# A change to a kernel

A Trainium2 kernel in raw Bass. Each change is traced through the code before it is run; then its result is given, and at the end why.

## The inputs

From the reference program:

~~~python
kernel_name = 'mk_hybrid_d1_jaxref_r8_fc9cd8'
~~~

The reference program's inputs, by name, type and shape:

~~~text
L0_attn_a_x: float32 [1, 1024, 256]
L0_attn_a_wq: float32 [2048, 256]
L0_attn_a_wk: float32 [512, 256]
L0_attn_a_wv: float32 [512, 256]
L0_attn_a_wo: float32 [256, 2048]
L0_attn_b_in_proj_w: float32 [1156, 256]
L0_attn_b_conv_w: float32 [640, 4]
L0_attn_b_conv_b: float32 [640]
L0_attn_b_dt_bias: float32 [4]
L0_attn_b_A_log: float32 [4]
L0_attn_b_D: float32 [4]
L0_attn_b_norm_w: float32 [512]
L0_attn_b_out_proj_w: float32 [256, 512]
L0_ffn_gate_w: float32 [8, 256]
L0_ffn_w_up: float32 [704, 256]
L0_ffn_w_gate: float32 [704, 256]
L0_ffn_w_down: float32 [256, 704]
L0_ffn_up_A: float32 [8, 16, 256]
L0_ffn_up_B: float32 [8, 704, 16]
L0_ffn_gate_A: float32 [8, 16, 256]
L0_ffn_gate_B: float32 [8, 704, 16]
L0_ffn_down_A: float32 [8, 16, 704]
L0_ffn_down_B: float32 [8, 256, 16]
~~~

## The kernel

This version passes the check below. Parts that the changes do not touch are left out, as marked.

~~~python
from contextlib import ExitStack
import numpy as np
import concourse.bass as bass
from concourse import mybir
F32 = mybir.dt.float32
F32R = mybir.dt.float32r
BF16 = mybir.dt.bfloat16
U16 = mybir.dt.uint16
U32 = mybir.dt.uint32
ALU = mybir.AluOpType
ACT = mybir.ActivationFunctionType
AX = mybir.AxisListType
P = 128
T = 1024
NT = T // P
# ... lines 16 to 19 left out
HI, LO = 0, 1
TERMS = ((HI, HI), (HI, LO), (LO, HI))
LN_EPS = 1e-5
MASKED = -1e30
HEADS, KV, HD = 16, 4, 128
GROUP = HEADS // KV
# ... lines 26 to 28 left out
NKEY = SINK + KWIN
# ... lines 30 to 38 left out
EXPERTS, RANK, HID = 8, 16, 704
# ... lines 40 to 42 left out
ALPHA = 2.0
SLOTS = 2
INNER, NH, STATE, CONV = 512, 4, 64, 4
CB = 6
INP_COLS = INNER + INNER + 2 * P
C_ID, C_AFTER, C_UPTO, C_ONES = (P * i for i in range(4))
B_ID, B_ECOL, B_M0 = 0, P, 2 * P
B_M1 = B_M0 + GROUP * P
B_MS = B_M1 + GROUP * NKEY
B_END = B_MS + NH * P
PR_CW, PR_CB, PR_NW, PR_D, PR_DTB, PR_AL, PR_GW = 0, 24, 30, 34, 38, 42, 46
# ... lines 54 to 65 left out
M_END = M_OUT + NH * D
M_CUTS = [0, 2 * KB * P, 6 * KB * P, M_OUT, M_END]
def build(nc, ins, out, phases=4):
    ctx = ExitStack()
    with ctx:
# ... lines 71 to 78 left out
        def at(name, shape, dt, offset):
            return nc.alloc_sbuf_tensor_at(name, shape, dt, offset=offset)
# ... lines 81 to 83 left out
        cb_bits = keep("const_bf16_bits", [P, B_END], U16)
        cb = cb_bits[:, :].bitcast(BF16)
# ... lines 86 to 98 left out
        A_W = -(-(A_K + KV * KTL * 4) // 32) * 32
        A_Q = A_W + 32768
# ... lines 101 to 104 left out
        assert END <= 229344, END
        ident = cf[:, C_ID:C_ID + P]
        identb = cb[:, B_ID:B_ID + P]
        ones = cf[:, C_ONES:C_ONES + P]
        PS = ctx.enter_context(nc.psum_tensor("psum", [P, 8, 512], F32))
        def bank(i):
            return PS[:, i, :]
# ... lines 112 to 120 left out
        def spread(ap, n):
            return ap.rearrange("p (a o) -> p a o", o=1).broadcast_to([ap.shape[0], ap.shape[1], n])
        def repeat(ap, n):
            return ap.rearrange("p (o a) -> p o a", o=1).broadcast_to([ap.shape[0], n, ap.shape[1]])
# ... lines 125 to 130 left out
        def layer_norm(x_ready, xt_free, banks, banks_free):
# ... lines 132 to 153 left out
            def norm_dve(e, h):
                xt_free(e, h)
                need(e, "rstd", h + 1)
                for t in range(HT * h, HT * h + HT):
                    e.tensor_scalar(xn(t), x[:, t, :], mv[:, t, 0:1], rstd[:, t:t + 1],
                                    ALU.subtract, ALU.mult).then_inc(LN["xn"], 1)
# ... lines 160 to 167 left out
            def hi_act(e, h):
                need(e, "tr", h + 1)
                for k in range(KB):
                    e.activation(xT[:, HI, k, HALF * h:HALF * h + HALF], bank(banks[h][k]),
                                 ACT.Copy).then_inc(LN["hi"], 1)
            def lo_dve(e, h):
                for k in range(KB):
                    need(e, "hi", 2 * h + k + 1)
                    seg = slice(HALF * h, HALF * h + HALF)
                    e.tensor_tensor(xT[:, LO, k, seg], bank(banks[h][k]), f32(xT[:, HI, k, seg]),
                                    ALU.subtract).then_inc(LN["lo"], 1)
# ... lines 179 to 188 left out
        def attention():
# ... lines 190 to 192 left out
            raw = at("w_raw", [P, 4, 1024], F32, A_W + 16384)
# ... lines 194 to 233 left out
            assert len(y_tile) == KV * NT
# ... lines 235 to 250 left out
            def sync(e):
                for n, name in enumerate(loads):
# ... lines 253 to 257 left out
                    e.dma_start(raw[:, n % 4, :], src).then_inc(s_raw[n % 4], 16)
            def w_hi(e, n):
                e.wait_ge(s_raw[n % 4], 16 * (n // 4 + 1))
                weight_free(e, n)
                e.activation(part(n, HI), raw[:, n % 4, :], ACT.Copy).then_inc(s_wh, 1)
            def w_lo(e, n):
                e.wait_ge(s_wh, n + 1)
                e.tensor_tensor(part(n, LO), raw[:, n % 4, :], f32(part(n, HI)), ALU.subtract).then_inc(s_wl, 1)
            def win(ap3, n):
                return bass.AP(ap3.tensor, ap3.offset + W0, [ap3.ap[0], (QT_LEN, n), (1, KWIN)])
            def gather(e, copy, which, k):
                src = xT[:, which, k, :]
                copy(xg_hl[:, which, k, :, SINK:NKEY], f32(win(src, NJ - 1)))
                return copy(xg_hl[:, which, k, :, 0:SINK], f32(repeat(xT[:, which, k, 0:SINK], NJ - 1)))
            def pe(e):
# ... lines 273 to 312 left out
                def scores(u):
# ... lines 314 to 322 left out
                    mask = cb[:, B_M0:B_M0 + GROUP * P] if j == 0 else cb[:, B_M1:B_M1 + GROUP * NKEY]
                    e.matmul(dst, identb[:, 0:qn], mask, start=True, stop=True)
                    for h in range(GROUP):
                        m = e.matmul(dst[:, h * nk:(h + 1) * nk], qT[:, h, Q0[j]:Q0[j] + qn],
                                     kT[:, g, KOFF[j]:KOFF[j] + nk], start=False, stop=True,
                                     skip_group_check=True)
# ... lines 329 to 378 left out
            def act(e):
                w_hi(e, 0)
                w_hi(e, 1)
                w_hi(e, 2)
# ... lines 383 to 386 left out
                for k in range(KB):
                    gather(e, lambda o, i: e.activation(o, i, ACT.Copy), HI, k).then_inc(s_xg, 1)
                def q_evac(n):
# ... lines 390 to 395 left out
                    e.activation(qT[:, h, HALF * half:HALF * half + HALF], bank(6), ACT.Copy,
                                 scale=float(HD) ** -0.5).then_inc(s_qt, 1)
                for j in range(NJ):
                    e.wait_ge(s_v, j + 1)
                    e.activation(v_hl[0:NK[j], HI, j, :], bank(4 + j % 2)[0:NK[j], :], ACT.Copy).then_inc(s_vhi, 1)
                    if j < 2 * GROUP:
                        q_evac(j)
                w_hi(e, 3)
                e.wait_ge(s_par, 16)
                e.wait_ge(s_cf, 16)
                e.activation(gw_hl[:, GW_PARTS:], cf[:, 0:GW_PAD - GW_PARTS], ACT.Copy, scale=0.0)
                e.activation(gw_hl[:, 0:GW_PARTS // 2], par[:, PR_GW:PR_END], ACT.Copy).then_inc(s_gwh, 1)
# ... lines 408 to 420 left out
                def pT_hi(u):
# ... lines 422 to 425 left out
                    e.activation(pT_hl[0:nk, u % 2, HI, 0:n], bank(2 + u % 2)[0:nk, 0:n], ACT.Copy).then_inc(s_phi, 1)
                def oT_hi(u):
# ... lines 428 to 431 left out
                    e.activation(oT_hl[:, HI, :, Q0[j]:Q0[j] + QN[j]],
                                 bank(4 + u % 2)[:, 0:GROUP * QN[j]].rearrange("p (h q) -> p h q", h=GROUP),
                                 ACT.Copy).then_inc(s_ohi, 1)
                for i in range(STEPS):
# ... lines 436 to 443 left out
                    if i in w_step:
                        w_hi(e, w_step[i])
                    if i == NU + 2:
                        early(phase, "hi0", e)
            def dve(e):
# ... lines 449 to 458 left out
                for k in range(KB):
                    gather(e, e.tensor_copy, LO, k).then_inc(s_xg, 1)
                for g in range(KV):
# ... lines 462 to 470 left out
                    e.tensor_copy(tiles[:, :, 0:SINK], repeat(keys[:, 0:SINK], NJ - 1)).then_inc(s_kev, 1)
                for j in range(NJ):
                    e.wait_ge(s_vhi, j + 1)
                    e.tensor_tensor(v_hl[0:NK[j], LO, j, :], bank(4 + j % 2)[0:NK[j], :],
                                    f32(v_hl[0:NK[j], HI, j, :]), ALU.subtract).then_inc(s_vlo, 1)
                e.wait_ge(s_gwh, 1)
                e.tensor_tensor(gw_hl[:, GW_PARTS // 2:GW_PARTS], par[:, PR_GW:PR_END], f32(gw_hl[:, 0:GW_PARTS // 2]),
                                ALU.subtract).then_inc(s_gwl, 1)
                def row_max(u):
# ... lines 480 to 484 left out
                    e.tensor_reduce(NEGM[0:qn, u % 4, :],
                                    bank(u % 2)[0:qn, 0:GROUP * nk].rearrange("p (h k) -> p h k", h=GROUP),
                                    AX.X, ALU.max, negate=True).then_inc(s_max, 1)
# ... lines 488 to 495 left out
                def pT_lo(u):
                    n, nk = GROUP * QN[units[u][1]], NK[units[u][1]]
                    e.wait_ge(s_phi, u + 1)
                    e.tensor_tensor(pT_hl[0:nk, u % 2, LO, 0:n], bank(2 + u % 2)[0:nk, 0:n],
                                    f32(pT_hl[0:nk, u % 2, HI, 0:n]), ALU.subtract).then_inc(s_plo, 1)
                def oT_lo(u):
# ... lines 502 to 504 left out
                    e.tensor_tensor(oT_hl[:, LO, :, seg],
                                    bank(4 + u % 2)[:, 0:GROUP * QN[j]].rearrange("p (h q) -> p h q", h=GROUP),
                                    f32(oT_hl[:, HI, :, seg]), ALU.subtract).then_inc(s_olo, 1)
# ... lines 508 to 512 left out
                for i in range(STEPS):
# ... lines 514 to 525 left out
                    for step, stage in ((NU, "veps0"), (NU + 1, "norm0"), (NU + 2, "lo0"), (NU + 3, "logits_copy0"),
                                        (NU + 4, "split0"), (NU + 4, "top0")):
                        if i == step:
                            early(phase, stage, e)
            def pool(e):
# ... lines 531 to 537 left out
                for i in range(NU + 1):
                    if i >= 1:
# ... lines 540 to 543 left out
                        e.tensor_tensor(p3, p3, spread(RDEN[0:qn, u % 4, :], nk), ALU.mult).then_inc(s_nrm, 1)
# ... lines 545 to 568 left out
        assert A_V + 2 * F_END * 4 <= A_W and A_W + F_END * 4 <= A_Q
        F_EVENTS = dict(lg=2, lgt=2, lgr=2, lgc=2, m8=NT, ix=NT, ixf=2, hot=4, mt=1, mtT=1, gm=1, dg=1, nm=1, nmc=1, ex=SLOTS, sum=1,
                        rs=1, wt=1, wb=4, wbc=4, u=4, uhi=4, ulo=4, mk=4, mk0=2, mk1=4, um_dve=4, um_pool=12,
                        dd0=4, dd=2, dh=2, dl=2, y=2, add=4)
        F_EVENTS |= {n: 2 * HB for n in "a b d sil0 sil1 t0 t1 ch0 ch1 mix mxh mxl".split()} | dict(chh=4 * HB, chl=4 * HB)
        FS = {n: sem(f"ffn_{n}") for n in F_EVENTS}
        def ffn(tag, first, before):
# ... lines 576 to 581 left out
            assert U_CH + 24576 <= 229344
# ... lines 583 to 617 left out
            def w_hi(e, n):
                e.wait_ge(s_fraw[n], 16)
                e.activation(w_hl[:, HI, piece(n)], f_raw[:, piece(n)], ACT.Copy).then_inc(s_fwh, 1)
            def w_lo(e, n):
                e.wait_ge(s_fwh, n + 1)
                e.tensor_tensor(w_hl[:, LO, piece(n)], f_raw[:, piece(n)], f32(w_hl[:, HI, piece(n)]),
                                ALU.subtract).then_inc(s_fwl_dve if n in F_LO_DVE else s_fwl_pool, 1)
# ... lines 625 to 651 left out
            def top(e, h):
# ... lines 653 to 662 left out
                if h:
                    e.tensor_reduce(MT, m8[:, :, 0:2].rearrange("p t k -> p k t"), AX.X, ALU.max).then_inc(FS["mt"], 1)
# ... lines 665 to 678 left out
            def masks(e, h):
                need(e, "ulo", 2 * h + 2)
                need(e, "hot", 2 * h + 2)
                for s in range(SLOTS):
                    for t in range(HT):
                        m = e.matmul(bank(4 + s)[:, t * P:(t + 1) * P], hot[:, s, HT * h + t, :], identb,
# ... lines 685 to 699 left out
            def base_lora(e, i):
# ... lines 701 to 705 left out
                for which in range(2):
                    m = three(e, bank(2 * which + i % 2), lambda w: blk(w, b, (FB_UPB, FB_GTB)[which]),
                              lambda w: um_hl[:, h, 0, which, w, :], False, True, skip_group_check=True)
                m.then_inc(FS["a"], 1)
            def pe(e):
                def second(i):
# ... lines 712 to 715 left out
                    for which in range(2):
                        m = three(e, bank(2 * which + i % 2), lambda w: blk(w, b, (FB_UPB, FB_GTB)[which]),
                                  lambda w: um_hl[:, h, 1, which, w, :], False, True, skip_group_check=True)
# ... lines 719 to 730 left out
                e.matmul(bank(7)[:, P:P + 2], ones[0:2, :], DG, start=True, stop=True).then_inc(FS["nm"], 1)
                lora_a(e, 1, (1,))
                need(e, "ex", SLOTS)
                e.matmul(bank(7)[:, P + 2:P + 4], ones, SUM, start=True, stop=True).then_inc(FS["sum"], 1)
                masks(e, 1)
                need(e, "wt", 1)
# ... lines 737 to 748 left out
                def down(i):
# ... lines 750 to 755 left out
                    for t in range(HT):
                        three(e, bank(4 + t // 2)[:, (t % 2) * D:(t % 2 + 1) * D],
                              lambda w: mix_hl[:, i % 2, w, t * P:(t + 1) * P],
                              lambda w: blk(w, b, FB_DN, D),
                              b == 0 and t % 2 == 0, False, skip_group_check=True)
# ... lines 761 to 764 left out
                def lora_down(h):
                    weights(e, [NPIECE - 1])
                    need(e, "dl", h + 1)
                    for t in range(HT):
                        m = three(e, bank(4 + t // 2)[:, (t % 2) * D:(t % 2 + 1) * D],
                                  lambda w: d_hl[:, w, t * P:(t + 1) * P], lambda w: w_hl[:, w, F_DB:F_DB + D],
                                  False, True, skip_group_check=True)
# ... lines 772 to 786 left out
            def act(e):
                def split(*pieces):
                    if first:
                        for n in pieces:
                            w_hi(e, n)
                def a_hi(h, parts=(0, 1)):
                    for which in parts:
                        need(e, "u", 2 * h + which + 1)
                        e.activation(us_hl[:, h, which, HI, :], bank(4 + which), ACT.Copy,
                                     scale=ALPHA).then_inc(FS["uhi"], 1)
                def mask0(h):
                    need(e, "mk", 2 * h + 1)
                    e.activation(mT[:, 0, half(h)], bank(4), ACT.Copy).then_inc(FS["mk0"], 1)
# ... lines 800 to 813 left out
                def silu(i, s):
                    need(e, "ab"[s], i + 1)
                    if i >= 1:
                        need(e, f"t{s}", i)
                    e.activation(sil[:, s, :], bank(i % 2), ACT.Silu).then_inc(FS[f"sil{s}"], 1)
# ... lines 819 to 822 left out
                for h in range(2):
                    silu(0, h)
                    for s in range(SLOTS):
                        need(e, "wb", 2 * h + s + 1)
                        e.activation(wb[:, s, half(h)], bank(wb_bank(h, s)), ACT.Copy).then_inc(FS["wbc"], 1)
                def hi_parts(i):
                    if i >= 2:
                        need(e, "d", i - 1)
                    for s in range(SLOTS):
                        need(e, f"ch{s}", i + 1)
                        e.activation(ch_hl[:, i % 2, s, HI, :], ch[:, i % 2, s, :], ACT.Copy).then_inc(FS["chh"], 1)
                    need(e, "mix", i + 1)
                    e.activation(mix_hl[:, i % 2, HI, :], mix[:, i % 2, :], ACT.Copy).then_inc(FS["mxh"], 1)
                def lora_hi(h):
# ... lines 837 to 839 left out
                    e.activation(d_hl[:, HI, :], dd[:, 2, :], ACT.Copy).then_inc(FS["dh"], 1)
                for i in range(N + 1):
                    if i == HB + 2:
                        lora_hi(0)
                    if 1 <= i < N:
                        silu(i, 0)
                    if i >= 2:
                        silu(i - 1, 1)
# ... lines 848 to 853 left out
            def dve(e):
# ... lines 855 to 858 left out
                def one_hot(h):
                    need(e, "ixf", h + 1)
                    seg = slice(HT * h, HT * h + HT)
                    for s in range(SLOTS):
                        e.tensor_tensor(hot[:, s, seg, :], repeat(cb[:, B_ECOL:B_ECOL + P], HT),
                                        spread(idxf[:, seg, s], P), ALU.is_equal).then_inc(FS["hot"], 1)
                def a_lo(h):
                    for which in range(2):
                        need(e, "uhi", 2 * h + which + 1)
                        e.scalar_tensor_tensor(out=us_hl[:, h, which, LO, :], in0=bank(4 + which), scalar=ALPHA,
                                               in1=f32(us_hl[:, h, which, HI, :]), op0=ALU.mult,
                                               op1=ALU.subtract).then_inc(FS["ulo"], 1)
                def mask1(h):
# ... lines 872 to 874 left out
                    e.tensor_tensor(mT[:, 2, half(h)], bank(5), mT[:, 0, half(h)], ALU.subtract).then_inc(FS["mk1"], 1)
                def gated(i, s):
# ... lines 877 to 879 left out
                    e.tensor_tensor(tt[:, s, :], bank(2 + i % 2), sil[:, s, :], ALU.mult).then_inc(FS[f"t{s}"], 1)
# ... lines 881 to 889 left out
                for which in range(2):
                    for w in (HI, LO):
                        e.tensor_tensor(um_hl[:, 0, 0, which, w, :], f32(us_hl[:, 0, which, w, :]),
                                        mT[:, 0, half(0)], ALU.mult).then_inc(FS["um_dve"], 1)
                top(e, 1)
                need(e, "mtT", 1)
                e.tensor_reduce(GM, bank(7)[0:2, 0:P], AX.X, ALU.max, negate=True).then_inc(FS["gm"], 1)
                need(e, "gm", 1)
                e.tensor_scalar(DG, ident[0:2, 0:2], GM, None, ALU.mult).then_inc(FS["dg"], 1)
# ... lines 899 to 905 left out
                e.tensor_tensor(WT, EX, spread(RS, NT), ALU.mult).then_inc(FS["wt"], 1)
# ... lines 907 to 910 left out
                def slot(i, s):
# ... lines 912 to 920 left out
                    e.tensor_tensor(ch[:, i % 2, s, :], tt[:, s, :], wb[:, s, half(h)], ALU.mult).then_inc(FS[f"ch{s}"], 1)
                def lo_parts(i):
                    for s in range(SLOTS):
                        need(e, "chh", 2 * i + s + 1)
                        e.tensor_tensor(ch_hl[:, i % 2, s, LO, :], ch[:, i % 2, s, :], f32(ch_hl[:, i % 2, s, HI, :]),
                                        ALU.subtract).then_inc(FS["chl"], 1)
                    need(e, "mxh", i + 1)
                    e.tensor_tensor(mix_hl[:, i % 2, LO, :], mix[:, i % 2, :], f32(mix_hl[:, i % 2, HI, :]),
                                    ALU.subtract).then_inc(FS["mxl"], 1)
                def lora_mask(h):
# ... lines 931 to 934 left out
                    for s in range(SLOTS):
                        e.scalar_tensor_tensor(out=dd[:, s, :], in0=bank(6 + s), scalar=ALPHA, in1=mT[:, s, half(h)],
                                               op0=ALU.mult, op1=ALU.mult).then_inc(FS["dd0"], 1)
# ... lines 938 to 940 left out
                    e.tensor_tensor(d_hl[:, LO, :], dd[:, 2, :], f32(d_hl[:, HI, :]), ALU.subtract).then_inc(FS["dl"], 1)
# ... lines 942 to 966 left out
            def pool(e):
# ... lines 968 to 971 left out
                def masked(h, s):
                    for which in range(2):
                        for w in (HI, LO):
                            e.tensor_tensor(um_hl[:, h, s, which, w, :], f32(us_hl[:, h, which, w, :]),
                                            mT[:, (0, 2)[s], half(h)], ALU.mult).then_inc(FS["um_pool"], 1)
# ... lines 977 to 1000 left out
            phase.update(early_stages(ln))
            phase.update(sync=sync, pe=pe, act=act, dve=dve, pool=pool, split0=split0,
                         logits0=lambda e: logits(e, 0), logits_copy0=lambda e: logits_copy(e, 0),
                         logits_tr0=lambda e: logits_tr(e, 0), top0=lambda e: top(e, 0),
                         lora_a0=lambda e: lora_a(e, 0), base_x0=lambda e: base_x(e, 0),
                         x_ready=lambda e, t: need(e, "add", t // 2 + 1),
                         xt_free=lambda e, h: need(e, "a", HB * (h + 1)),
                         free=lambda e: need(e, "add", 4),
                         banks_free=lambda e: need(e, "t1", N - 1),
                         um0_done=lambda e: need(e, "b", HB), loop_done=lambda e: need(e, "d", N))
            return phase
        def mixer(before):
            wm_hl = at("ssd_w_hl", [P, 2, M_END], F32R, A_W)
            w0_hl = at("ssd_w0_hl", [P, 2, M_CUTS[1]], F32R, A_Q + 47104)
            m_raw = at("ssd_w_raw", [P, M_END], F32, A_Q)
            GAP = A_V + 2 * F_END * 4
            XR = T + CONV - 1
            xr = [at(f"conv_in{n}", [P, XR], F32, o) for n, o in enumerate((GAP, A_Q + 4 * M_END))]
            sd = at("ssd_small", [P, 13 * 32], F32, GAP + 4128)
            assert GAP + 4128 + 13 * 128 <= A_W
            Z0 = A_Q + 4 * M_END + 4128
            zs = at("silu_z", [P, NH, T], F32, Z0)
            xs = at("xs", [P, NH, T], F32, Z0 + 16384)
            xsD = at("xs_D", [P, NH, T], F32, Z0 + 32768)
# ... lines 1025 to 1046 stand in the diff
                            lambda e, h: before["banks_free"](e) if h == 0 else before["free"](e))
# ... lines 1048 to 1053 stand in the diff
            after_copy = {}
            for n in range(2 * NB):
                former = [m for m in range(n) if IN_BANK[m] == IN_BANK[n]]
                after_copy[n] = former[-1] + 1 if former else 0
            PIECE_OF = [0, 0, 1, 1, 1, 1, 2, 2, 2, 2]
            def piece(n):
                return slice(M_CUTS[n], M_CUTS[n + 1])
            def w_part(n, which):
                return w0_hl[:, which, :] if n == 0 else wm_hl[:, which, piece(n)]
            def w_hi(e, n):
                e.wait_ge(S["raw"], 16 * 4)
                e.activation(w_part(n, HI), m_raw[:, piece(n)], ACT.Copy).then_inc(S["wh"], 1)
            def w_lo(e, n):
                e.wait_ge(S["wh"], n + 1)
                e.tensor_tensor(w_part(n, LO), m_raw[:, piece(n)], f32(w_part(n, HI)),
                                ALU.subtract).then_inc(S[f"wl{n}"], 1)
            def in_proj(e, n):
                b, h = order[n]
                w_of = w0_hl if b < 2 else wm_hl
                e.wait_ge(S[f"wl{PIECE_OF[b]}"], 1)
                e.wait_ge(S["ipx"], after_copy[n])
                for k in range(KB):
                    o = M_IN + (b * KB + k) * P
                    m = three(e, bank(IN_BANK[n]), lambda w: w_of[:, w, o:o + P], lambda w: xT[:, w, k, half(h)],
                              k == 0, k == KB - 1)
                m.then_inc(S["ip"], 1)
            def in_proj0(e):
                ln["ready"](e, 0)
                for n in range(2):
                    in_proj(e, n)
            def half(h):
                return slice(HALF * h, HALF * h + HALF)
            def tile(c):
                return slice(P * c, P * c + P)
            def sync(e):
                before["um0_done"](e)
                for n in range(4):
                    e.dma_start(m_raw[:, piece(n)], ins["ssd"][:, piece(n)]).then_inc(S["raw"], 16)
            def pe(e):
                ln["tr"](e, 1)
                ln["ready"](e, 1)
                in_proj(e, 2)
                in_proj(e, 3)
                before["free"](e)
                e.wait_ge(S["ipx"], 3)
                for t in range(NT):
                    m = e.transpose(bank(7)[:, t * NH:(t + 1) * NH],
                                    xr[1][0:NH, CONV - 1 + t * P:CONV - 1 + (t + 1) * P], ident[0:NH, 0:NH])
                m.then_inc(S["dt"], 1)
                for n in range(4, 2 * NB):
# ... lines 1104 to 1121 stand in the diff
                        m = e.transpose(bank(3)[:, tile(h)], xs[:, h, tile(c)], ident)
                    m.then_inc(S["xt"], 1)
                def outputs(c):
                    e.wait_ge(S["ce"], c + 1)
# ... lines 1126 to 1133 stand in the diff
                            m = e.matmul(bank(4)[:, tile(h)], st[c % 2][0:STATE, h, :], ce[c % 2][0:STATE, h, :],
                                         start=False, stop=True)
                    m.then_inc(S["Y"], 1)
                    if c < NT - 1:
                        e.wait_ge(S["xdd"], c + 1)
                        e.wait_ge(S["bt"], c + 1)
                        e.matmul(bank(5)[0:STATE, :], btok[:, c % 2, :], xdd[c % 2].rearrange("p h l -> p (h l)"),
                                 start=True, stop=True).then_inc(S["St"], 1)
                def project(c):
                    if c == 0:
                        e.wait_ge(S["wl3"], 1)
                    if c >= 2:
                        e.wait_ge(S["fin"], c - 1)
                    if c == 1:
                        e.wait_ge(S["dt_dve"], 1)
                    e.wait_ge(S["g2"], c + 1)
                    for h in range(NH):
                        m = e.matmul(bank(6 + c % 2)[:, D:D + 1], g2[c % 2][:, h, :], ones[:, 0:1], start=h == 0,
                                     stop=h == NH - 1)
                    m.then_inc(S["ss"], 1)
                    e.wait_ge(S["glo"], c + 1)
                    for h in range(NH):
                        o = M_OUT + h * D
                        m = three(e, bank(6 + c % 2)[:, 0:D], lambda w: (g_hi, g_lo)[w][:, h, :],
                                  lambda w: wm_hl[:, w, o:o + D], h == 0, h == NH - 1)
                    m.then_inc(S["O"], 1)
                for i in range(NT + 2):
                    if i < NT:
                        decays(i)
                    if 1 <= i <= NT:
                        outputs(i - 1)
                    if i == NT:
                        early(phase, "tr0", e)
                    if i == NT + 1:
                        for stage in ("logits0", "lora_a0", "logits_tr0", "base_x0"):
                            early(phase, stage, e)
                    if i >= 2:
                        project(i - 2)
# ... lines 1172 to 1177 stand in the diff
                    b, h = order[n]
                    e.wait_ge(S["ip"], n + 1)
                    if h == 0 and b >= 2:
                        if b == 3:
                            e.wait_ge(S["dt"], 1)
                        else:
                            e.wait_ge(S["cv"], CONV * (CONVS.index(b - 2) + 1))
                    e.activation(xr[b % 2][:, CONV - 1 + HALF * h:CONV - 1 + HALF * h + HALF], bank(IN_BANK[n]),
                                 ACT.Copy).then_inc(S["ipx"], 1)
                def silu_z(n):
                    b, h = order[n]
                    e.wait_ge(S["ip"], n + 1)
                    e.wait_ge(S["sl"], 2)
                    e.activation(zs[:, b - CB, half(h)], bank(IN_BANK[n]), ACT.Silu).then_inc(S["ipx"], 1)
                def silu(b):
                    e.wait_ge(S["cv"], CONV * (CONVS.index(b) + 1))
                    if b == 0:
                        for n, rows in enumerate((slice(STATE, P), slice(0, STATE))):
                            e.activation(bcT[0:STATE, n, :], cb_pre[rows, :], ACT.Silu).then_inc(S["sl"], 1)
                        return
                    e.activation(dst(b), dst(b), ACT.Silu).then_inc(S["sl"], 1)
                    e.wait_ge(S["sl"], b + 1)
                    e.activation(xsD[:, b - 2, :], dst(b), ACT.Copy,
                                 scale=par[:, PR_D + b - 2:PR_D + b - 1]).then_inc(S["xd"], 1)
                for n in range(4):
                    conv_in(n)
                e.activation(AN, par[:, PR_AL:PR_AL + NH], ACT.Exp).then_inc(S["dt_act"], 1)
                e.wait_ge(S["dt_dve"], 2)
                e.activation(E1, AV, ACT.Exp, scale=-1.0).then_inc(S["dt_act"], 1)
                for n in range(4, 8):
                    conv_in(n)
# ... lines 1209 to 1225 stand in the diff
                        e.wait_ge(S["de"], c + 1)
                        if c >= 2:
                            e.wait_ge(S["xdd"], c - 1)
                            e.wait_ge(S["ce"], c - 1)
                            e.wait_ge(S["st1"], c - 2)
                        e.activation(Lm[c % 2].rearrange("p h l -> p (h l)"), bank(0), ACT.Exp).then_inc(S["L"], 1)
                        e.activation(ecs[c % 2][0:STATE].rearrange("p h l -> p (h l)"), bank(1)[0:STATE, :],
                                     ACT.Exp).then_inc(S["L"], 1)
                        e.wait_ge(S["G"], c + 1)
# ... lines 1235 to 1240 stand in the diff
                        c = i - 1
                        e.wait_ge(S["g"], c + 1)
# ... lines 1243 to 1248 stand in the diff
                w_lo(e, 1)
                ln["norm"](e, 1)
                ln["lo"](e, 1)
                e.wait_ge(S["raw"], 16 * 4)
                for h in range(NH):
                    o = M_OUT + h * D
                    e.tensor_scalar(m_raw[:, o:o + D], m_raw[:, o:o + D], par[:, PR_NW + h:PR_NW + h + 1], None,
                                    ALU.mult).then_inc(S["nw"], 1)
                w_lo(e, 2)
                def conv(b):
                    k0 = CONV * CONVS.index(b)
                    tap = lambda k: par[:, PR_CW + CONV * b + k:PR_CW + CONV * b + k + 1]
                    e.wait_ge(S["ipx"], order.index((b, 1)) + 1)
                    e.tensor_scalar(dst(b), xr[b % 2][:, CONV - 1:XR], tap(CONV - 1),
                                    par[:, PR_CB + b:PR_CB + b + 1], ALU.mult, ALU.add).then_inc(S["cv"], 1)
                    for k in range(CONV - 1):
                        e.wait_ge(S["cv"], k0 + k + 1)
                        e.scalar_tensor_tensor(out=dst(b), in0=xr[b % 2][:, k:k + T], scalar=tap(k), in1=dst(b),
                                               op0=ALU.mult, op1=ALU.add).then_inc(S["cv"], 1)
                e.wait_ge(S["pad"], 1)
                t3 = lambda a: a.rearrange("p (t h) -> p t h", h=NH)
                done = [0]
                def step(i):
                    i.then_inc(S["dt_dve"], 1)
                    done[0] += 1
                    e.wait_ge(S["dt_dve"], done[0])
                e.wait_ge(S["dt"], 1)
                step(e.tensor_tensor(t3(V), t3(bank(7)[:, 0:NT * NH]), repeat(par[:, PR_DTB:PR_DTB + NH], NT), ALU.add))
                step(e.scalar_tensor_tensor(out=AV, in0=V, scalar=-1.0, in1=V, op0=ALU.mult, op1=ALU.max))
                step(e.tensor_scalar(RL, V, 0.0, None, ALU.max))
                conv(0)
                e.wait_ge(S["dt_act"], 2)
                step(e.tensor_scalar(U1, E1, 1.0, None, ALU.add))
                step(e.tensor_scalar(D1, U1, -1.0, None, ALU.add))
                step(e.tensor_scalar(Z1, D1, 0.0, None, ALU.is_equal))
                step(e.tensor_tensor(N1, D1, Z1, ALU.add))
                step(e.reciprocal(R1, N1))
                step(e.tensor_tensor(SP, R1, E1, ALU.mult))
                step(e.tensor_scalar(AN, AN, -1.0, None, ALU.mult))
                conv(2)
                e.wait_ge(S["dt_act"], 3)
                step(e.tensor_tensor(N1, L1, Z1, ALU.add))
# ... lines 1291 to 1296 stand in the diff
                    if c == 0:
                        e.wait_ge(S["ip"], 2 * NB)
                        for n in range(4):
# ... lines 1300 to 1306 stand in the diff
                    if i == NT:
                        early(phase, "norm0", e)
                    c = i
# ... lines 1310 to 1321 stand in the diff
                        e.tensor_tensor(ce[c % 2][0:STATE], ecs[c % 2][0:STATE], repeat(bcT[0:STATE, 1, tile(c)], NH),
                                        ALU.mult).then_inc(S["ce"], 1)
                    if 1 <= i <= NT:
                        c = i - 1
                        new = st[(c + 1) % 2][0:STATE]
                        if c < NT - 1:
                            if c:
                                e.tensor_tensor(st_t[0:STATE], st[c % 2][0:STATE],
                                                ecs[c % 2][0:STATE, :, P - 1:P].broadcast_to([STATE, NH, P]),
                                                ALU.mult).then_inc(S["st1"], 1)
                                e.wait_ge(S["st1"], c)
                            e.wait_ge(S["St"], c + 1)
                            add = bank(5)[0:STATE, :].rearrange("p (h l) -> p h l", h=NH)
                            if c:
                                e.wait_ge(S["Y"], c)
                                e.tensor_tensor(new, add, st_t[0:STATE], ALU.add).then_inc(S["st"], 1)
                            else:
                                e.tensor_copy(new, add).then_inc(S["st"], 1)
                        e.wait_ge(S["Y"], c + 1)
                        if c >= 2:
                            e.wait_ge(S["glo"], c - 1)
                            e.wait_ge(S["g2"], c - 1)
                        e.wait_ge(S["xd"], NH)
                        e.tensor_tensor(gy[c % 2], bank(4).rearrange("p (h l) -> p h l", h=NH), xsD[:, :, tile(c)],
# ... lines 1346 to 1348 left out
                        e.wait_ge(S["ghi"], c + 1)
                        e.tensor_tensor(g_lo, gy[c % 2], f32(g_hi), ALU.subtract).then_inc(S["glo"], 1)
                    if i >= 3:
                        c = i - 3
                        e.wait_ge(S["ri"], c + 1)
                        e.scalar_tensor_tensor(out=x[:, c, :], in0=bank(6 + c % 2)[:, 0:D], scalar=RI[:, c:c + 1],
                                               in1=x[:, c, :], op0=ALU.mult, op1=ALU.add).then_inc(S["fin"], 1)
                        early(phase, "stats", e, c)
                        if c == HT - 1:
                            early(phase, "veps0", e)
                    if 2 <= i < NT + 2:
                        c = i - 2
                        e.wait_ge(S["O"], c + 1)
                        e.tensor_scalar(VE[:, c:c + 1], bank(6 + c % 2)[:, D:D + 1], 1.0 / INNER, 1e-5, ALU.mult,
                                        ALU.add).then_inc(S["ve"], 1)
                    if i == NT:
                        early(phase, "logits_copy0", e)
                    if i == NT + 1:
                        early(phase, "top0", e)
            def pool(e):
                before["free"](e)
                for n in range(2):
                    i = e.memset(xr[n][:, 0:CONV - 1], 0.0)
# ... lines 1372 to 1378 stand in the diff
                    if c < NT - 1:
                        e.wait_ge(S["X"], c + 1)
                        e.wait_ge(S["L"], 2 * c + 2)
                        if c >= 2:
                            e.wait_ge(S["St"], c - 1)
                        e.tensor_tensor(xdd[c % 2], xd[c % 2], Lm[c % 2][:, :, P - 1:P].broadcast_to([P, NH, P]),
                                        ALU.mult).then_inc(S["xdd"], 1)
                    if 1 <= i <= NT:
# ... lines 1387 to 1396 stand in the diff
                        e.tensor_tensor(RI[:, c:c + 1], VE[:, c:c + 1], minus_half[:, 0:1], ALU.pow).then_inc(S["ri"], 1)
            def banks_free(e):
                e.wait_ge(S["L"], 2 * NT)
                e.wait_ge(S["st"], NT - 1)
            def banks_free2(e):
                e.wait_ge(S["wt"], NT)
                e.wait_ge(S["bt"], NT)
                e.wait_ge(S["y"], NT)
            phase.update(early_stages(ln))
            phase.update(w_hi0=lambda e: w_hi(e, 0), w_lo0=lambda e: w_lo(e, 0), in_proj0=in_proj0)
            phase.update(sync=sync, pe=pe, act=act, dve=dve, pool=pool, spare=5, banks_free=banks_free,
                         banks_free2=banks_free2, us_free=lambda e: e.wait_ge(S["y"], NT),
                         x_ready=lambda e, t: e.wait_ge(S["fin"], t + 1),
                         xt_free=lambda e, h: e.wait_ge(S["ip"], 2 * NB),
                         free=lambda e: e.wait_ge(S["fin"], NT))
            return phase
        att = attention()
        chain = [att]
        if phases >= 2:
            chain.append(ffn("f0", True, chain[-1]))
        if phases >= 3:
            chain.append(mixer(chain[-1]))
        if phases >= 4:
# ... lines 1420 to 1424 left out
        def _(e):
# ... lines 1426 to 1430 left out
            e.dma_start(cb_bits[:, :], ins["cb"]).then_inc(s_cb, 16)
# ... lines 1432 to 1463 left out
def constants():
    r, c = np.arange(P)[:, None], np.arange(P)[None, :]
    cf = np.concatenate([r == c, r > c, r <= c, np.ones((P, P))], 1)
# ... lines 1467 to 1472 left out
    cb = np.concatenate([r == c, np.broadcast_to(c // RANK, (P, P)), drop(m0, GROUP), drop(m1, GROUP), drop(ms, NH)], 1)
    bits = cb.astype(np.float32).view(np.uint32) >> 16
    return cf.astype(np.float32), bits.astype(np.uint16)
def pack(i):
# ... lines 1477 to 1492 left out
    ip = a["attn_b_in_proj_w"]
    z, xbc, dt = ip[:INNER], ip[INNER:2 * INNER + 2 * STATE], ip[2 * INNER + 2 * STATE:]
    B, C = slice(INNER, INNER + STATE), slice(INNER + STATE, INNER + 2 * STATE)
# ... lines 1496 to 1499 left out
    par = [cw.reshape(CB, P, CONV).transpose(1, 0, 2), cbias.reshape(CB, P).T,
           a["attn_b_norm_w"].reshape(NH, P).T, row(a["attn_b_D"]), row(a["attn_b_dt_bias"]), row(a["attn_b_A_log"]),
           kmaj(a["ffn_gate_w"])]
    cf, cb = constants()
    return {
        "x": a["attn_a_x"].reshape(T, D), "cf": cf, "cb": cb,
# ... lines 1506 to 1523 left out
~~~

## The check

Each version is built for the chip and then run in the instruction-level simulator with its race detector on. The run must end, and the outputs must be finite and agree with the reference within bounds. A version can fail by a data race, a semaphore race, a deadlock, NaN or inf, wrong values, a read of memory that it has not written, or a refusal by the build. The simulator fills memory that was never written with NaN and refuses most reads of bytes that still belong to an earlier tile.

## Change 1, to the kernel above

~~~diff
--- before.py
+++ after.py
@@ -1025,22 +1025,25 @@
             bcT = at("bcT", [P, 2, T], F32, Z0 + 49152)
             assert Z0 + 57344 <= 229344
             V, AV, E1, U1, L1, D1, Z1, N1, R1, SP, DT, AA, RL = (sd[:, 32 * i:32 * i + 32] for i in range(13))
+            AAH, AAL = V, AV
             AN, VE, RI = sm[:, 0:4], sm[:, 8:16], sm[:, 16:24]
             slots = ([A_W + 2048 * i for i in range(5)] + [A_W + 4 * M_END + 2048 * i for i in range(5)]
                      + [A_Q + 2048 * i for i in range(9)] + [A_W + 8 * M_END + 2048 * i for i in range(2)]
                      + [GAP, GAP + 2048])
             def pair(name, dt=F32):
                 return [at(f"{name}{n}", [P, NH, P], dt, slots.pop(0))[:, :, :] for n in range(2)]
-            ar, Lm, ecs, xd, xdd, wt = (pair(n) for n in ("ar", "decay", "expcs", "x_dt", "x_dt_decay", "w_mix"))
+            ar_hi, Lm, ecs, xd, xdd, wt = (pair(n, F32R if n == "ar_hi" else F32) for n in ("ar_hi", "decay", "expcs", "x_dt", "x_dt_decay", "w_mix"))
             ce, st, gy, g2 = (pair(n) for n in ("c_exp", "state", "gated", "gated_sq"))
             st_t = at("state_decayed", [P, NH, P], F32, slots.pop(0))[:, :, :]
             g_hi, g_lo = (at(n, [P, NH, P], F32R, slots.pop(0))[:, :, :] for n in ("g_hi", "g_lo"))
             btok = at("b_tok", [P, 2, STATE], F32, Z0 + 57344)
-            assert Z0 + 58368 <= 229344 and not slots
+            ar_lo = at("ar_lo", [P, NH, P], F32R, Z0 + 57856)[:, :, :]
+            after_r, ones_r = (at(n, [P, P], F32R, Z0 + o)[:, :] for n, o in (("after_r", 59904), ("ones_r", 60416)))
+            assert Z0 + 60928 <= 229344 and not slots
             CONVS = [0] + list(range(2, CB))
             dst = lambda b: cb_pre[:, :] if b == 0 else xs[:, b - 2, :]
             cb_pre = at("conv_cb", [P, T], F32, Z0 + 4096 * (NH - 1))
-            names = ("raw wh wl0 wl1 wl2 wl3 nw pad ip ipx cv sl xd dt dt_dve dt_act ar de L G xt X xdd wt ce Y St st1 st y g ghi glo g2 ss "
+            names = ("arl cst raw wh wl0 wl1 wl2 wl3 nw pad ip ipx cv sl xd dt dt_dve dt_act ar de L G xt X xdd wt ce Y St st1 st y g ghi glo g2 ss "
                      "ve ri O fin bt").split()
             S = {n: sem(f"ssd_{n}") for n in names}
             ln = layer_norm(before["x_ready"], before["xt_free"], ((0, 2), (1, 3)),
@@ -1048,6 +1051,7 @@
             phase = {"next": {}}
             upto = cf[:, C_UPTO:C_UPTO + P]
             after = cf[:, C_AFTER:C_AFTER + P]
+            DT_DONE = 16
             NB = CB + NH
             order = [(0, 0), (1, 0), (1, 1), (0, 1)] + [(b, h) for b in (2, 3, 6, 4, 7, 5, 8, 9) for h in range(2)]
             IN_BANK = [0, 2, 1, 3] + [4 + n % 3 for n in range(4, 2 * NB)]
@@ -1104,18 +1108,23 @@
                     in_proj(e, n)
                 def decays(c):
                     e.wait_ge(S["ar"], c + 1)
+                    e.wait_ge(S["arl"], c + 1)
                     if c == 0:
                         e.wait_ge(S["ipx"], 4)
+                        e.wait_ge(S["cst"], 1)
                         e.wait_ge(S["sl"], CB)
                     else:
                         e.wait_ge(S["L"], 2 * c)
                         e.wait_ge(S["wt"], c)
                         e.wait_ge(S["bt"], c)
                         e.wait_ge(S["X"], c)
-                    rhs = ar[c % 2].rearrange("p h l -> p (h l)")
-                    e.matmul(bank(0), identb, cb[:, B_MS:B_END], start=True, stop=False)
-                    e.matmul(bank(0), after, rhs, start=False, stop=True)
-                    e.matmul(bank(1)[0:STATE, :], ones[:, 0:STATE], rhs, start=True, stop=True).then_inc(S["de"], 1)
+                    rhs = [a.rearrange("p h l -> p (h l)") for a in (ar_hi[c % 2], ar_lo)]
+                    e.matmul(bank(0), identb, cb[:, B_MS:B_END], start=True, stop=True)
+                    for w in (HI, LO):
+                        e.matmul(bank(0), after_r, rhs[w], start=False, stop=True, skip_group_check=True)
+                    for w in (HI, LO):
+                        m = e.matmul(bank(1), ones_r, rhs[w], start=w == HI, stop=w == LO)
+                    m.then_inc(S["de"], 1)
                     e.matmul(bank(2)[:, 0:P], bcT[0:STATE, 0, tile(c)], bcT[0:STATE, 1, tile(c)], start=True, stop=True)
                     e.transpose(bank(2)[:, P:P + STATE], bcT[0:STATE, 0, tile(c)], ident[0:STATE, 0:STATE]).then_inc(S["G"], 1)
                     for h in range(NH):
@@ -1126,8 +1135,7 @@
                     if c:
                         e.wait_ge(S["st"], c)
                         e.wait_ge(S["y"], c)
-                    else:
-                        e.wait_ge(S["X"], 1)
+                    e.wait_ge(S["X"], c + 1)
                     for h in range(NH):
                         m = e.matmul(bank(4)[:, tile(h)], xd[c % 2][:, h, :], wt[c % 2][:, h, :], start=True, stop=c == 0)
                         if c:
@@ -1172,6 +1180,8 @@
             def act(e):
                 before["loop_done"](e)
                 w_hi(e, 1)
+                e.activation(after_r, after, ACT.Copy)
+                e.activation(ones_r, ones, ACT.Copy).then_inc(S["cst"], 1)
                 ln["hi"](e, 1)
                 w_hi(e, 2)
                 def conv_in(n):
@@ -1209,17 +1219,17 @@
                 e.wait_ge(S["dt_dve"], 4)
                 e.activation(L1, U1, ACT.Ln).then_inc(S["dt_act"], 1)
                 silu(0)
-                e.wait_ge(S["nw"], NH)
-                w_hi(e, 3)
-                silu(2)
                 for n in range(8, 2 * NB, 2):
                     b = order[n][0]
                     take = silu_z if b >= CB else conv_in
                     take(n)
                     take(n + 1)
                     if b < CB:
-                        silu(b - 1)
-                silu(CB - 1)
+                        silu(b - 2)
+                e.wait_ge(S["nw"], NH)
+                w_hi(e, 3)
+                for b in (CB - 2, CB - 1):
+                    silu(b)
                 for i in range(NT + 1):
                     c = i
                     if c < NT:
@@ -1235,6 +1245,15 @@
                         if c >= 2:
                             e.wait_ge(S["St"], c - 1)
                         e.activation(btok[:, c % 2, :], bank(2)[:, P:P + STATE], ACT.Copy).then_inc(S["bt"], 1)
+                        e.wait_ge(S["xt"], c + 1)
+                        if c >= 2:
+                            e.wait_ge(S["Y"], c - 1)
+                        if c == 0:
+                            e.wait_ge(S["dt_dve"], DT_DONE)
+                        for h in range(NH):
+                            m = e.activation(xd[c % 2][:, h, :], bank(3)[:, tile(h)], ACT.Copy,
+                                             scale=DT[:, c * NH + h:c * NH + h + 1])
+                        m.then_inc(S["X"], 1)
                     if i == NT:
                         early(phase, "hi0", e)
                     if i >= 1:
@@ -1243,6 +1262,9 @@
                         if c:
                             e.wait_ge(S["O"], c)
                         e.activation(g_hi, gy[c % 2], ACT.Copy).then_inc(S["ghi"], 1)
+                        if c >= 2:
+                            e.wait_ge(S["ss"], c - 1)
+                        e.activation(g2[c % 2], gy[c % 2], ACT.Square).then_inc(S["g2"], 1)
             def dve(e):
                 ln["stats"](e, *range(HT, NT))
                 ln["veps"](e, 1)
@@ -1291,6 +1313,8 @@
                 step(e.tensor_tensor(SP, N1, SP, ALU.mult))
                 step(e.tensor_tensor(DT, SP, RL, ALU.add))
                 step(e.tensor_tensor(t3(AA), t3(DT), repeat(AN, NT), ALU.mult))
+                step(e.tensor_copy(AAH.bitcast(F32R), AA))
+                step(e.tensor_tensor(AAL, AA, AAH, ALU.subtract))
                 for b in range(3, CB):
                     conv(b)
                 def make_ar(c):
@@ -1300,7 +1324,7 @@
                             e.wait_ge(S[f"wl{n}"], 1)
                     if c >= 2:
                         e.wait_ge(S["de"], c - 1)
-                    e.tensor_tensor(ar[c % 2], repeat(upto, NH), spread(AA[:, c * NH:(c + 1) * NH], P),
+                    e.tensor_tensor(ar_hi[c % 2], repeat(upto, NH), spread(AAH[:, c * NH:(c + 1) * NH], P),
                                     ALU.mult).then_inc(S["ar"], 1)
                 make_ar(0)
                 for i in range(NT + 3):
@@ -1310,12 +1334,8 @@
                     if c + 1 < NT:
                         make_ar(c + 1)
                     if c < NT:
-                        e.wait_ge(S["xt"], c + 1)
                         if c >= 2:
                             e.wait_ge(S["Y"], c - 1)
-                            e.wait_ge(S["xdd"], c - 1)
-                        e.tensor_tensor(xd[c % 2], bank(3).rearrange("p (h l) -> p h l", h=NH),
-                                        spread(DT[:, c * NH:(c + 1) * NH], P), ALU.mult).then_inc(S["X"], 1)
                         e.wait_ge(S["L"], 2 * c + 2)
                         e.wait_ge(S["bt"], c + 1)
                         e.tensor_tensor(wt[c % 2], repeat(bank(2)[:, 0:P], NH), Lm[c % 2], ALU.mult).then_inc(S["wt"], 1)
@@ -1372,7 +1392,17 @@
                 i.then_inc(S["pad"], 1)
                 ln["rstd"](e, 1)
                 w_lo(e, 3)
+                def make_ar_lo(c):
+                    if c == 0:
+                        e.wait_ge(S["dt_dve"], DT_DONE)
+                    else:
+                        e.wait_ge(S["de"], c)
+                    e.tensor_tensor(ar_lo, repeat(upto, NH), spread(AAL[:, c * NH:(c + 1) * NH], P),
+                                    ALU.mult).then_inc(S["arl"], 1)
+                make_ar_lo(0)
                 for i in range(NT + 2):
+                    if i + 1 < NT:
+                        make_ar_lo(i + 1)
                     if i == NT:
                         early(phase, "rstd0", e)
                     c = i
@@ -1387,10 +1417,6 @@
                         c = i - 1
                         e.wait_ge(S["y"], c + 1)
                         e.tensor_tensor(gy[c % 2], gy[c % 2], zs[:, :, tile(c)], ALU.mult).then_inc(S["g"], 1)
-                        e.wait_ge(S["g"], c + 1)
-                        if c >= 2:
-                            e.wait_ge(S["ss"], c - 1)
-                        e.tensor_tensor(g2[c % 2], gy[c % 2], gy[c % 2], ALU.mult).then_inc(S["g2"], 1)
                     if i >= 2:
                         c = i - 2
                         e.wait_ge(S["ve"], c + 1)
~~~

### Trace

**Step 1. Hunks in order.**
- Names: `AAH, AAL = V, AV`; `ar` becomes the F32R pair `ar_hi`; new `ar_lo`, `after_r`, `ones_r` at Z0+57856, 59904, 60416; semaphores `arl`, `cst`; `DT_DONE = 16`.
- PE `decays`: two new waits; F32R hi/lo matmuls into banks 0 and 1, bank 1 on all 128 partitions. `outputs`: `X >= c+1` always.
- ACT: constants and `cst`; silu reordered, `w_hi(3)` later; xd moved here from DVE (bank 3, `X`); g2 moved here from Pool.
- DVE: two more `step`s; `make_ar` uses AAH; xd removed with waits `xt` and `xdd`.
- Pool: `make_ar_lo` and `arl`; g2 removed with waits `g` and `ss`.

**Step 2. Space.** `btok` is 2·64·4 = 512 bytes, so it ends at Z0+57856, where `ar_lo` (2048 bytes) starts. It ends at 59904; two 512-byte tiles end at 60928, matching the assert. Slots: 5+5+9+2+2 = 23, and ten pairs plus three singles = 23. Z0 rests on A_Q, whose base is left out, so the total cannot be formed. Growth over the old asserted end is 2560 bytes.

**Step 3. DT_DONE.** Steps: V 1, AV 2, RL 3, U1 4, D1 5, Z1 6, N1 7, R1 8, SP 9, AN 10, N1 11, SP 12, DT 13, AA 14, AAH 15, AAL 16. The constant is the exact total.

**Step 4. Do AAH and AAL overwrite live data?** V is last read by RL (step 3). AV is read by ACT for E1; DVE passed `dt_act >= 2` before step 4. Both are free by step 15. `step(e.tensor_copy(AAH.bitcast(F32R), AA))` rounds, and AAL holds the remainder. Both Pool and DVE multiply by 0/1, so ar_hi stays exact and ar_lo is rounded only in the small part. Pool already writes F32R-style splits through `um_hl`.

**Step 5. Matmuls.** The mask goes to bank 0 with start=True, then two accumulating matmuls with start=False. No other start touches bank 0 between, so the bits set by the mask make both add. Bank 1 uses start only for w=HI. N = 512 floats is one bank. Widening bank 1 to 128 partitions overwrites only unused rows; `L >= 2c` orders it after both Exp reads, and `ipx >= 4` covers c=0.

**Step 6. Constants.** ACT writes `after_r` and `ones_r` after `before["loop_done"]`, and PE waits `cst >= 1` at c=0. Could the bytes still belong to an FFN tile? `loop_done` means `d >= N`, so ch_hl and mix_hl are done, but d_hl and w_hl are read by `lora_down(1)`. Their addresses are in lines left out; only `U_CH + 24576` near the same upper limit is printed. The overlap is undecided by printed lines and suggests nothing against the change. ar_lo is written by Pool after `before["free"]`.

**Step 7. Silu order.** Order n=8,9 is b=6; 10,11 b=4; 12,13 b=7; 14,15 b=5; then 8 and 9. silu(0) makes `sl` 2. b=4 calls silu(2): `cv >= 8`, `sl` becomes 3 = b+1. b=5 calls silu(3): `cv >= 12`, `sl` 4. Then silu(4) gives 5, silu(5) gives 6 = CB. conv_in(10) waits cv 8 and conv_in(14) waits cv 12, so the silus in the loop wait for nothing new. DVE conv(5) waits ipx 16, which conv_in(15) gives. b=9 writes zs[:,3], the bytes of cb_pre, behind silu(0) and `sl >= 2`.

**Step 8. Late w_hi(3).** It reads m_raw from A_Q+10240 (KB=2, D=256), where st[1] and gy[0] later lie. `make_ar(0)` waits wl0 to wl3 through `range(4)` and ip 20, so DVE writes come after Pool's `w_lo(3)`. ACT's first writes into the slots wait `de >= 1`, which needs ar. No cycle: DVE finishes all convs before wl3; ACT reaches w_hi(3) needing ipx and cv only; Pool's w_lo(3) precedes `make_ar_lo(0)`.

**Step 9. ar_lo, one buffer.** c=0 waits dt_dve 16. c=1 waits de 1, c=4 waits de 4, c=7 waits de 7: each time decays(c-1) has read it, since `de` sits on the last F32R matmul and matmuls finish in order. Pool trip i blocks on decays(i), which needs arl i+1 (Pool trip i-1), L, X, bt of ACT trip i-1 and wt of DVE trip i-1. None needs Pool trip i. Trip 7 makes none.

**Step 10. xd on ACT.** RAW: `xt >= c+1`, DT by dt_dve 16, scale column c·NH+h matches the `p (t h)` layout. WAR on xd[c%2] at c=2: outputs(0) by `Y >= 1`; Pool's xdd(0) by `xdd >= 1` in the L block of the same ACT trip. At c=7 the wait is xdd 6 of 7. Bank 3 rewrite: decays waits `X >= c`. `m.then_inc` is on the fourth activation; ScalarE is strict FIFO. Readers: outputs and Pool both wait `X >= c+1`.

**Step 11. Waits removed from DVE.** `xt` also stood before the read of bank 2; `bt >= c+1` follows ACT's `G >= c+1`. `xdd` guarded xd only. wt keeps `Y >= c-1`. PE sees wt through `ce`, incremented after wt on DVE.

**Step 12. Bank 3 hand-over.** `banks_free2` names wt, bt and y, not X; wt no longer implies the bank 3 read. y = NT follows DVE's `Y >= NT`, and outputs(7) waited `X >= 8`. The early `tr0` is also issued on PE after outputs(7), so it is ordered.

**Step 13. g2 on ACT.** It reads gy after `g >= c+1`, waits `ss >= c-1` for project(c-2), and DVE rewrites gy after `g2 >= c-1`. Trip 1: g2(0). Trip 4: g2(3) waits ss 2, from project(1) in PE trip 3. Trip 8: g2(7) waits ss 6, from project(5) in PE trip 7. g_hi(7) waits O 7, from project(6), needing g2 7 from ACT trip 7. No cycle. `hi0` precedes g_hi as before; g2(7) then precedes project(7), which sits after the early stages.

**Step 14. Semaphores.** X and g2 move wholly to one engine; arl and cst have one incrementer each. No wait mixes sources.

**Step 15. Weighing.** The riskiest access is ACT's overwrite of xd while Pool may read it, closed by `e.wait_ge(S["xdd"], c - 1)` in the L block. The single ar_lo is closed by `e.wait_ge(S["de"], c)`. What remains is the unseen placement of `after_r` against late FFN tiles and the space assert. A pass is expected.

Verdict before the run: it passes the check (chance of passing: 82 in 100).

### Result

The version passed the check.

## Why change 1 passed

A near version failed with a data race:

~~~text
RaceCondition: Single-core race (core 0)
READ(x_dt1_108) without proper synchronization with prior op WRITE(x_dt1_108) which is Activation instruction #521, but this READ is only synchronized with Activation instructions through #520.
Prior Instruction I-5034 : ACT Activation wait:S[ssd_Y]>=6 out=[dt.float32@x_dt1_108_set:[[512, 128], [1, 128]]] in=[dt.float32@psum_set+1536:[[4096, 128], [1, 128]], 0, dt.float32@ssd_small_96_set+348:[[416, 128], [1, 1]], 0] func=ActivationFunctionType.Copy 
[cut]
~~~

From that version to this one:

~~~diff
--- before.py
+++ after.py
@@ -1136,6 +1136,5 @@
                         e.wait_ge(S["st"], c)
                         e.wait_ge(S["y"], c)
-                    else:
-                        e.wait_ge(S["X"], 1)
+                    e.wait_ge(S["X"], c + 1)
                     for h in range(NH):
                         m = e.matmul(bank(4)[:, tile(h)], xd[c % 2][:, h, :], wt[c % 2][:, h, :], start=True, stop=c == 0)
~~~

The change moves the `xd` write from DVE to ACT. Before, DVE wrote `xd` ahead of `wt` and `ce`, so PE's `e.wait_ge(S["ce"], c + 1)` also covered `xd`. Now ACT writes `xd` after `btok`. Of ACT's work for the same chunk DVE waits before `ce` only for `L` and `bt`, so `ce` says nothing about that chunk's `X`.

For chunks 0 to 6 another line also covers the read: `decays(c + 1)` runs before `outputs(c)` and executes `e.wait_ge(S["X"], c)` with its own c one higher. For chunk 7, trip 8 calls no `decays`. Only `e.wait_ge(S["X"], c + 1)` in `outputs`, here X >= 8, orders the read.

In `outputs` the near version waited for X only at chunk 0, and its message fits chunk 7. `ssd_Y >= 6` is c - 1. The target is `x_dt1`. Scale element 348 is 10·32 + 28, that is `DT` column 7·4 + 0, so head 0. Activation #521 is thus the first of four `xd` writes. Synchronization through #520 likely ends at the `btok` copy, which `bt` signals.

The deciding rule, from the message, is that a read needs a wait reaching the other engine's write. With `m.then_inc(S["X"], 1)` on the fourth activation and ScalarE strict FIFO per the Trainium skill, X >= 8 covers all four heads.

The trace in hindsight. The forecast was right. Step 10 decided it: `outputs` and Pool "both wait `X >= c+1`"; step 12 even names the critical value, "outputs(7) waited `X >= 8`". The trace did not note that `decays` already covers chunks 0 to 6, so that chunk 7 alone hangs on the new line, and step 15 ranked the `xdd` wait as riskiest instead. One sentence of step 8 is false: ACT does not reach `w_hi(e, 3)` "needing ipx and cv only". ACT increments `ipx` itself; on the way it waits among others for `ip` from PE and for `dt_dve` and `cv` from DVE, and directly before the call for `S["nw"]` at NH. DVE increments `nw` before its convs, so no cycle follows and the conclusion of step 8 stands. Recounted: 16 `step` calls, 23 slots, 2560 bytes of growth, xdd 6 of 7 at c = 7. Step 6 rested on left-out FFN addresses and step 2 on a left-out base; the pass settles both for this build and simulator run, while a chip run is not run.

To carry over. When a producer moves to another engine, list the readers that were covered through a later semaphore of the old engine, and check the last trip separately, where a wait in the next trip's code no longer runs.
